# A change to a kernel

A Trainium2 kernel in raw Bass. Each change is traced through the code before it is run; then its result is given, and at the end why.

## The inputs

From the reference program:

~~~python
kernel_name = 'mk_gnn_preln_d1_gnn_r64_351d08'
_drawn_inputs = setup_inputs
def setup_inputs(seed: int=0):
    np.random.seed(seed)
    _w = jnp.asarray
    def _rec_inputs():
        import jax
        import jax.numpy as jnp
        _gk = jax.random.key(seed)
        x = -0.0001006 + 1 * jax.random.normal(jax.random.fold_in(_gk, 1), (100000, 96), jnp.float32)
        src = jax.random.randint(jax.random.fold_in(_gk, 2), (25000,), 0, 100000, jnp.int32)
        dst = jax.random.randint(jax.random.fold_in(_gk, 3), (25000,), 0, 100000, jnp.int32)
        _o = jnp.argsort(dst, stable=True)
        src = src[_o]
        dst = dst[_o]
        edge_attr_64 = 0.000189758 + 1.00013 * jax.random.normal(jax.random.fold_in(_gk, 11), (25000, 64), jnp.float32)
        return (x, src, dst, edge_attr_64)
    x, src, dst, edge_attr_64 = _rec_inputs()
    def _L0_gnn_setup():
        import jax, jax.numpy as jnp
        import numpy as np
        N, E = (50000, 12500)
        NODE_DIM, EDGE_DIM = (96, 64)
        IN_DIM = 2 * NODE_DIM + EDGE_DIM
        key = jax.random.key(seed)
        k = jax.random.split(key, 7)
        h = jax.random.normal(k[0], (N, NODE_DIM), dtype=jnp.float32)
        edge_index = jax.random.randint(k[1], (2, E), 0, N, dtype=jnp.int64)
        edge_attr = jax.random.normal(k[2], (E, EDGE_DIM), dtype=jnp.float32)
        s = 1.0 / np.sqrt(IN_DIM)
        W_e = jax.random.uniform(k[3], (IN_DIM, NODE_DIM), jnp.float32, -s, s)
        b_e = jax.random.uniform(k[4], (NODE_DIM,), jnp.float32, -s, s)
        W_n = jax.random.uniform(k[5], (IN_DIM, NODE_DIM), jnp.float32, -s, s)
        b_n = jax.random.uniform(k[6], (NODE_DIM,), jnp.float32, -s, s)
        return {'h': h, 'edge_index': edge_index, 'edge_attr': edge_attr, 'W_e': W_e, 'b_e': b_e, 'W_n': W_n, 'b_n': b_n}
    _L0_gnn_all = _L0_gnn_setup()
    _L0_gnn_in = {k: v for k, v in _L0_gnn_all.items() if k in ('W_e', 'b_e', 'W_n', 'b_n')}
    del _L0_gnn_all
    return {'x': x, 'src': src, 'dst': dst, 'edge_attr_64': edge_attr_64, 'L0_gnn_W_e': _L0_gnn_in['W_e'], 'L0_gnn_b_e': _L0_gnn_in['b_e'], 'L0_gnn_W_n': _L0_gnn_in['W_n'], 'L0_gnn_b_n': _L0_gnn_in['b_n']}
def setup_inputs(seed=0):
    import zlib
    import numpy as np
    out = dict(_drawn_inputs(seed))
    spreads = {}
    factors = {'L0_gnn_b_e': 28.764, 'L0_gnn_b_n': 21.866}
    for name, (base, spread) in spreads.items():
        noise = np.random.default_rng([zlib.crc32(name.encode()), seed]).standard_normal(out[name].shape)
        drawn = base * np.exp(spread * noise) if base else spread * noise
        out[name] = jnp.asarray(drawn.astype(out[name].dtype))
    for name, factor in factors.items():
        out[name] = (out[name] * factor).astype(out[name].dtype)
    return out
~~~

## The kernel

This version passes the check below. Parts that the changes do not touch are left out, as marked.

~~~python
import concourse.bass as bass
from concourse import mybir
from contextlib import ExitStack
FP32 = mybir.dt.float32
I32 = mybir.dt.int32
ALU = mybir.AluOpType
ACT = mybir.ActivationFunctionType
AX = mybir.AxisListType
P = 128
NODES, D = 100000, 96
EDGES, DE = 25000, 64
IN = 2 * D + DE
TILES = -(-EDGES // P)
TB = 4
STEPS = TILES // TB
LAST_EDGES = EDGES - (TILES - 1) * P
# ... lines 17 to 24 stand in the diff
SLACK = AHEAD * CHUNK - (TB - 1) * (CHUNK // TB)
assert STEPS * TB == TILES and OUTER * NS + 1 == STEPS and STEPS * CHUNK >= NODES > (STEPS - 1) * CHUNK
def build(nc, x, src, dst, edge_attr, w_e, b_e, w_n, b_n, out, count_table):
    ctx = ExitStack()
    with ctx:
        def sb(name, shape, dt=FP32):
            return ctx.enter_context(nc.sbuf_tensor(name, shape, dt))
        def pb(name, shape):
            return ctx.enter_context(nc.psum_tensor(name, shape, FP32))
        def sem(name):
            return ctx.enter_context(nc.semaphore(name))
        def sems(name):
            return [sem(f"{name}{u}") for u in range(NS)]
        ident = sb("ident", [P, P])
        ones = sb("ones", [P, P])
        later = sb("later", [P, P])
        weights = sb("weights", [P, 2, 2 * D])
        bias = sb("bias", [1, 2 * D])
# ... lines 43 to 52 left out
        violations = sb("violations", [P, 1])
        skip = sb("skip", [P, 1])
        flag = sb("flag", [P, 1], I32)
        dst_col = sb("dst_col", [P, 1 + TILES])
        next_col = sb("next_col", [P, TILES])
        gather_f = sb("gather_f", [P, TILES + (NS - 1) * TB, 2])
        scatter_f = sb("scatter_f", [P, TILES])
        gather_idx = [sb(f"gather_idx{u}", [P, TB, 2], I32) for u in range(NS)]
        scatter_idx = [sb(f"scatter_idx{u}", [P, TB], I32) for u in range(NS)]
        node_x = [sb(f"node_x{u}", [P, R, D]) for u in range(NS)]
        node_out = [sb(f"node_out{u}", [P, R, D]) for u in range(NS)]
# ... lines 64 to 70 stand in the diff
        stats = sb("stats", [P, ROWS, 6])
        half_diff = sb("half_diff", [P, ROWS])
        mean2 = [sb(f"mean2_{u}", [P, ROWS]) for u in range(NS)]
        sq_sum = sb("sq_sum", [P, ROWS])
        diff_sq = sb("diff_sq", [P, ROWS])
        var96 = sb("var96", [P, ROWS])
        log_var = sb("log_var", [P, ROWS])
        rough = sb("rough", [P, ROWS])
# ... lines 79 to 98 stand in the diff
        r_mask = sb("r_mask", [P, 1])
        r_count = sb("r_count", [P, 1])
        r_count_new = sb("r_count_new", [P, 1])
        r_inv = sb("r_inv", [P, 1])
# ... lines 103 to 118 stand in the diff
        s_prep = sem("s_prep")
        s_cols = sem("s_cols")
        s_cols_out = sem("s_cols_out")
        s_viol = sem("s_viol")
        s_viol_ps = sem("s_viol_ps")
        s_flag = sem("s_flag")
        s_ones = sem("s_ones")
        node_loaded = sems("node_loaded")
        edge_loaded = sems("edge_loaded")
        across_loaded = sems("across_loaded")
        gathered = sems("gathered")
        node_stored = sems("node_stored")
        scattered = sems("scattered")
        gather_idx_ready = sem("gather_idx_ready")
        stats_done = sem("stats_done")
        parts_done = sem("parts_done")
        diff_sq_done = sem("diff_sq_done")
        var_done = sem("var_done")
        log_var_done = sem("log_var_done")
        rough_done = sem("rough_done")
        newton1_done = sem("newton1_done")
        newton2_done = sem("newton2_done")
# ... lines 141 to 158 stand in the diff
        sum_done = sem("sum_done")
        count_done = sem("count_done")
        inv_done = sem("inv_done")
        final_done = sem("final_done")
        pool_go = sem("pool_go")
        r_zeroed = sem("r_zeroed")
        r_written = sem("r_written")
        r_diag_done = sem("r_diag_done")
        r_across_done = sem("r_across_done")
        r_same_done = sem("r_same_done")
        r_later_done = sem("r_later_done")
        r_sum_done = sem("r_sum_done")
# ... lines 171 to 177 left out
        def steps(eng, step, tail, peeled=1):
            for i in range(NS * peeled):
                step(i, i // NS, i % NS)
            with eng.Fori(peeled, OUTER) as o:
                for u in range(NS):
                    step(o * NS + u, o, u)
            for i in range(STEPS - 1, STEPS + tail):
                step(i, i // NS, i % NS)
        def back(i, o, u, n):
            return i - n, o - (1 if n % NS > u else 0) - n // NS, (u - n) % NS
        def runs_step(i):
            return not isinstance(i, int) or 0 <= i < STEPS
        def wait(eng, semaphore, value):
            if not isinstance(value, int) or value > 0:
                eng.wait_ge(semaphore, value)
        def chunk_of(t, i):
            if isinstance(i, int):
                first = min(i * CHUNK, NODES - CHUNK)
                return t[first:first + CHUNK, :].rearrange("(p r) d -> p r d", p=P)
            v = t[0:(STEPS - 1) * CHUNK, :].rearrange("(c p r) d -> c p r d", p=P, r=R)
            return v[bass.ds(i, 1), :, :, :].rearrange("a p r d -> (a p) r d")
        WHOLE = (STEPS - 1) * TB * P
        @block.sync
        def _(sp):
            sp.wait_ge(s_pad, 1)
            half = P * P
            full = (TILES - 1) * P
            for n, (t, shift_by) in enumerate(((dst, 0), (dst, 1), (src, 0))):
                sp.dma_start(index_rows[:, n, 0, :], t[shift_by:shift_by + half].rearrange("(t e) -> t e", e=P)).then_inc(s_load, 16)
                sp.dma_start(index_rows[0:TILES - 1 - P, n, 1, :],
                             t[half + shift_by:full + shift_by].rearrange("(t e) -> t e", e=P)).then_inc(s_load, 16)
                k = LAST_EDGES - shift_by
                sp.dma_start(index_rows[TILES - 1 - P:TILES - P, n, 1, 0:k],
                             t[full + shift_by:EDGES].rearrange("(a e) -> a e", a=1)).then_inc(s_load, 16)
            def step(i, o, u):
                j, oj, uj = back(i, o, u, NS)
                if runs_step(j):
                    wait(sp, node_sum_done, j + 1)
                    if isinstance(j, int) and j == STEPS - 1:
                        sp.wait_ge(node_stored[(j - 1) % NS], 16 * ((j - 1) // NS + 1))
                    sp.dma_start(chunk_of(out, j), node_out[uj][:, :, :]).then_inc(node_stored[uj], 16)
                if runs_step(i):
                    sp.dma_start(node_x[u][:, :, :], chunk_of(x, i)).then_inc(node_loaded[u], 16)
                    wait(sp, trans_done[1], i - NS + 1)
                    wait(sp, same_done, i - NS + 1)
                    if isinstance(i, int) and i == STEPS - 1:
                        t0, m = WHOLE, (TB - 1) * P
                        sp.dma_start(concat[u][:, 0:TB - 1, 2 * D:IN],
                                     edge_attr[t0:t0 + m, :].rearrange("(t p) f -> p t f", p=P)).then_inc(edge_loaded[u], 16)
                        sp.dma_start(concat[u][0:LAST_EDGES, TB - 1, 2 * D:IN],
                                     edge_attr[t0 + m:EDGES, :]).then_inc(edge_loaded[u], 16)
                        a = dst_across[u][:, :, :].rearrange("p t e -> p (t e)")
                        sp.dma_start(a[:, 0:EDGES - t0], dst[t0:EDGES].partition_broadcast(P)).then_inc(across_loaded[u], 16)
                    else:
                        ev = edge_attr[0:WHOLE, :].rearrange("(b t p) f -> b p t f", t=TB, p=P)
                        dv = dst[0:WHOLE].rearrange("(b e) -> b e", e=TB * P)
                        if isinstance(i, int):
# ... lines 235 to 238 left out
                        sp.dma_start(concat[u][:, :, 2 * D:IN], e_src).then_inc(edge_loaded[u], 16)
                        sp.dma_start(dst_across[u][:, :, :].rearrange("p t e -> p (t e)"),
                                     d_src.partition_broadcast(P)).then_inc(across_loaded[u], 16)
            steps(sp, step, NS)
            for u in range(NS):
                sp.wait_ge(node_stored[u], 16 * ((STEPS - 1 - u) // NS + 1))
        @block.gpsimd
        def _(pool):
            nc.gpsimd.memset(ident[:, :], 0.0).then_inc(s_const, 1)
            nc.gpsimd.memset(ones[:, :], 1.0).then_inc(s_const, 1)
            for b in range(2):
                nc.gpsimd.iota(limit_i[:, b:b + 1], pattern=[[0, 1]], base=(CHUNK // TB) * P * b + SLACK,
                               channel_multiplier=CHUNK // TB).then_inc(s_const, 1)
            pool.wait_ge(s_const, 4)
            nc.gpsimd.affine_select(out=ident[:, :], in_=ident[:, :], compare_op=ALU.not_equal, fill=1.0, base=0,
                                    pattern=[[-1, P]], channel_multiplier=1).then_inc(s_const, 1)
            nc.gpsimd.affine_select(out=later[:, :], in_=ones[:, :], compare_op=ALU.is_gt, fill=0.0, base=0,
                                    pattern=[[-1, P]], channel_multiplier=1).then_inc(s_const, 1)
            def step(i, o, u):
                if runs_step(i):
                    wait(pool, gather_idx_ready, i + 1)
                    wait(pool, base_done, i - NS + 1)
                    pool.sem_inc(pool_go, 1)
                    for t in range(TB):
                        for side in range(2):
                            nc.gpsimd.indirect_dma_start(
# ... lines 265 to 275 stand in the diff
                    pool.sem_inc(pool_go, 1)
                    for t in range(TB):
                        nc.gpsimd.indirect_dma_start(
# ... lines 279 to 292 stand in the diff
                    nc.gpsimd.indirect_dma_start(out=r_count[:, :], out_offset=None, in_=count_table,
                                                 in_offset=bass.IndirectOffsetOnAxis(ap=r_gather[:, :], axis=0)
                                                 ).then_inc(r_gathered, 16)
                    pool.wait_ge(r_new_done, t + 1)
                    pool.sem_inc(pool_go, 1)
                    nc.gpsimd.indirect_dma_start(out=count_table, in_=r_count_new[:, :], in_offset=None,
                                                 out_offset=bass.IndirectOffsetOnAxis(ap=r_scatter[:, :], axis=0),
                                                 bounds_check=NODES - 1, oob_is_err=False).then_inc(r_written, 16)
                    pool.wait_ge(r_written, t * 16 + 32)
                with pool.Fori(0, TILES) as t:
                    pool.wait_ge(r_idx_done, t + TILES + 1)
                    pool.sem_inc(pool_go, 1)
                    nc.gpsimd.indirect_dma_start(out=r_count[:, :], out_offset=None, in_=count_table,
# ... lines 306 to 309 left out
                                                 ).then_inc(r_gathered, 16)
                    pool.wait_ge(r_new_done, t + TILES + 1)
                    pool.sem_inc(pool_go, 1)
                    nc.gpsimd.indirect_dma_start(out=out, in_=r_row_new[:, :], in_offset=None,
                                                 out_offset=bass.IndirectOffsetOnAxis(ap=r_scatter[:, :], axis=0),
                                                 bounds_check=NODES - 1, oob_is_err=False).then_inc(r_written, 16)
                    pool.wait_ge(r_written, t * 16 + 16 * TILES + 32)
        @block.scalar
        def _(act):
            for n, w in enumerate((w_e, w_n)):
# ... lines 320 to 365 stand in the diff
            nc.vector.memset(index_rows[:, 2, :, :], 0).then_inc(s_pad, 1)
            nc.vector.memset(dst_col[:, 0:1], -1.0).then_inc(s_pad, 1)
            nc.vector.memset(gather_f[:, TILES:, :], 0.0)
            nc.vector.memset(messages[:, :, D:D + 1], 1.0).then_inc(s_ones, 1)
            dve.wait_ge(s_load, 16 * 13)
            dve.wait_ge(s_const, 6)
            chain = [0]
            def link(ins):
                chain[0] += 1
                ins.then_inc(s_prep, 1)
                dve.wait_ge(s_prep, chain[0])
            nc.vector.tensor_copy(limit[:, :], limit_i[:, :])
            link(nc.vector.tensor_copy(index_rows_f[:, :, :, :], index_rows[:, :, :, :]))
            dst_r, next_r = index_rows_f[:, 0, :, :], index_rows_f[:, 1, :, :]
            nc.vector.tensor_tensor(broken[:, :, :], dst_r, next_r, ALU.is_gt)
            link(nc.vector.tensor_scalar(real[:, :, :], dst_r, PAD, None, ALU.is_lt))
            for b in range(2):
                last = nc.vector.scalar_tensor_tensor(out=ahead[:, b, :], in0=dst_r[:, b, :], scalar=limit[:, b:b + 1],
                                                      in1=real[:, b, :], op0=ALU.is_ge, op1=ALU.mult)
            link(nc.vector.tensor_tensor(runs[:, :], dst_r[:, :, 0], dst_r[:, :, P - 1], ALU.is_equal))
            link(nc.vector.tensor_tensor(broken[:, :, :], broken[:, :, :], ahead[:, :, :], ALU.add))
            link(nc.vector.tensor_tensor(runs[:, :], runs[:, :], real[:, :, 0], ALU.mult))
            nc.vector.tensor_reduce(broken_sum[:, :], broken[:, :, :], AX.XY, ALU.add)
            link(nc.vector.tensor_reduce(runs_sum[:, :], runs[:, :], AX.X, ALU.add))
            nc.vector.tensor_tensor(violations[:, :], broken_sum[:, :], runs_sum[:, :], ALU.add).then_inc(s_viol, 1)
            cols = cols_ps[:, :, :].rearrange("p b e -> p (b e)")
            dve.wait_ge(s_cols, 1)
            nc.vector.tensor_copy(dst_col[:, 1:1 + TILES], cols[:, 0:TILES]).then_inc(s_cols_out, 1)
            dve.wait_ge(s_cols_out, 1)
            nc.vector.tensor_scalar(gather_f[:, 0:TILES, 1], dst_col[:, 1:1 + TILES], float(NODES - 1), None, ALU.min)
# ... lines 396 to 402 stand in the diff
            link(nc.vector.tensor_scalar(next_col[:, :], next_col[:, :], skip[:, 0:1], PAD, ALU.max, ALU.mult))
            link(nc.vector.tensor_tensor(scatter_f[:, :], next_col[:, :], dst_col[:, 1:1 + TILES], ALU.add))
            def gather_columns(i, u):
                cols4 = bass.ds(i * TB, TB) if not isinstance(i, int) else slice(i * TB, (i + 1) * TB)
                nc.vector.tensor_copy(gather_idx[u][:, :, :], gather_f[:, cols4, :]).then_inc(gather_idx_ready, 1)
            for u in range(NS):
                gather_columns(u, u)
            def tiles_of(i, first=0):
                if isinstance(i, int):
# ... lines 412 to 417 stand in the diff
                    if not isinstance(n, int) or n < STEPS:
                        gather_columns(n, u)
                    for r in range(2 * TB):
                        nc.vector.bn_stats(stats[:, r, :], edge_x[u][:, r // 2, r % 2, :])
                    dve.wait_ge(node_loaded[u], o * 16 + 16)
                    for r in range(R):
                        last = nc.vector.bn_stats(stats[:, 2 * TB + r, :], node_x[u][:, r, :])
                    last.then_inc(stats_done, 1)
                    wait(dve, stats_done, i + 1)
                    nc.vector.tensor_tensor(half_diff[:, :], stats[:, :, 1], stats[:, :, 4], ALU.subtract).then_inc(parts_done, 1)
                    nc.vector.scalar_tensor_tensor(out=sq_sum[:, :], in0=stats[:, :, 2], scalar=D * EPS, in1=stats[:, :, 5],
                                                   op0=ALU.add, op1=ALU.add).then_inc(parts_done, 1)
                    nc.vector.tensor_tensor(mean2[u][:, :], stats[:, :, 1], stats[:, :, 4], ALU.add).then_inc(parts_done, 1)
                    wait(dve, parts_done, i * 3 + 3)
                    nc.vector.tensor_tensor(diff_sq[:, :], half_diff[:, :], half_diff[:, :], ALU.mult).then_inc(diff_sq_done, 1)
# ... lines 433 to 498 stand in the diff
                dve.wait_ge(r_mask_done, n * 2 + 2)
# ... lines 500 to 506 stand in the diff
                    nc.vector.tensor_tensor(r_count_new[:, :], r_count[:, :], r_ps[:, D:D + 1], ALU.add).then_inc(r_new_done, 1)
                with dve.Fori(0, TILES) as t:
                    tile_indices(t, t + TILES)
                    dve.wait_ge(r_gathered, t * 32 + 16 * TILES + 32)
                    nc.vector.tensor_scalar(r_count_new[:, :], r_count[:, :], 1.0, None, ALU.max).then_inc(r_clamped, 1)
                    dve.wait_ge(r_clamped, t + 1)
                    nc.vector.reciprocal(r_inv[:, :], r_count_new[:, :]).then_inc(r_inv_done, 1)
                    dve.wait_ge(r_inv_done, t + 1)
                    nc.vector.scalar_tensor_tensor(out=r_row_new[:, :], in0=r_ps[:, 0:D], scalar=r_inv[:, 0:1], in1=r_row[:, :],
                                                   op0=ALU.mult, op1=ALU.add).then_inc(r_new_done, 1)
        @block.tensor
        def _(pe):
            pe.wait_ge(s_const, 6)
            pe.wait_ge(s_prep, 1)
            for n, row in enumerate((0, 1, 2)):
                if n:
                    pe.wait_ge(s_cols_out, n)
                nc.tensor.transpose(cols_ps[:, 0, :], index_rows_f[:, row, 0, :], ident[:, :])
# ... lines 525 to 557 stand in the diff
                    wait(pe, final_done, j)
                    for t in range(TB):
                        if isinstance(j, int):
                            cur, prev = messages[:, j * TB + t, :], messages[:, max(j * TB + t - 1, 0), :]
                        else:
                            cur = messages[:, bass.ds(j * TB + t, 1), :].rearrange("p a c -> p (a c)")
                            prev = messages[:, bass.ds(j * TB + (t - 1), 1), :].rearrange("p a c -> p (a c)")
# ... lines 565 to 580 stand in the diff
                with pe.Fori(0, TILES) as t:
                    tile_sums(t, t + TILES)
_INS = ["x", "src", "dst", "edge_attr_64", "L0_gnn_W_e", "L0_gnn_b_e", "L0_gnn_W_n", "L0_gnn_b_n"]
def kernel(**inputs):
    import numpy as _np
    import concourse.bacc as _bacc
    from concourse import mybir as _mybir
    from concourse.bass_utils import run_bass_kernel_spmd as _run
    nc = _bacc.Bacc("TRN2", target_bir_lowering=False, num_devices=1)
    arrays, args = {}, []
# ... lines 591 to 594 left out
    out = nc.dram_tensor("out", (NODES, D), FP32, kind="ExternalOutput").ap()
    count_table = nc.dram_tensor("count_table", (NODES, 1), FP32, kind="Internal").ap()
    build(nc, *args, out, count_table)
    return _run(nc, [arrays], core_ids=[0]).results[0]["out"]
~~~

## The check

Each version is built for the chip and then run in the instruction-level simulator with its race detector on. The run must end, and the outputs must be finite and agree with the reference within bounds. A version can fail by a data race, a semaphore race, a deadlock, NaN or inf, wrong values, a read of memory that it has not written, or a refusal by the build. The simulator fills memory that was never written with NaN and refuses most reads of bytes that still belong to an earlier tile. The race detector takes semaphore waits and drains, with what follows from them, as order. Queue order serves between TensorE's matmuls and transposes, except in the row-tile case below; on another engine it does not order a compute instruction's write after an earlier compute instruction's read, whatever the distance. It also counts as data races, when nothing orders them, two engines on one PSUM bank and 32-partition quadrant, reads included; two matmuls from different row tiles of one tiling mode into one bank and quadrant; and two Pool instructions in which different Q7 cores both read or both write the same 16 partitions, the cores being counted from each operand's start partition. A wait on an engine's compute instruction covers its earlier compute instructions. Most reads of SBUF or PSUM bytes last written under another tensor's name are refused, padding included.

## Change 1, to the kernel above

~~~diff
--- before.py
+++ after.py
@@ -17,8 +17,9 @@
 R = 16
 CHUNK = P * R
 ROWS = 2 * TB + R
-NS = 3
+NS = 4
 OUTER = (STEPS - 1) // NS
+BY_DVE = 5
 PAD = float(1 << 20)
 AHEAD = 2
 EPS = 1e-5
@@ -64,7 +65,7 @@
         edge_x = [sb(f"edge_x{u}", [P, TB, 2, D]) for u in range(NS)]
         concat = [sb(f"concat{u}", [P, TB, IN]) for u in range(NS)]
         dst_across = [sb(f"dst_across{u}", [P, TB, P], I32) for u in range(NS)]
-        base = [sb(f"base{u}", [P, TB, D]) for u in range(NS)]
+        base = [sb(f"base{u}", [P, TB, D]) for u in range(2)]
         final = [sb(f"final{u}", [P, TB, D]) for u in range(NS)]
         rstd = [sb(f"rstd{u}", [P, ROWS]) for u in range(NS)]
         shift = [sb(f"shift{u}", [P, ROWS]) for u in range(NS)]
@@ -79,20 +80,19 @@
         rough_sq = sb("rough_sq", [P, ROWS])
         correction = sb("correction", [P, ROWS])
         concat_t = sb("concat_t", [P, 2, 2, 2, P])
-        relu_n = sb("relu_n", [P, TB, D])
-        exp_both = sb("exp_both", [P, TB, 2 * D])
-        log_n = sb("log_n", [P, TB, D])
-        gate_den = sb("gate_den", [P, TB, D])
+        magnitude = sb("magnitude", [P, TB, 2 * D])
+        log1p = sb("log1p", [P, TB, 2 * D])
+        log_gate = sb("log_gate", [P, TB, D])
         gate = sb("gate", [P, TB, D])
         softplus = sb("softplus", [P, TB, D])
         same = sb("same", [P, 2, TB, P])
         count = sb("count", [P, TB])
         inv_count = sb("inv_count", [P, TB])
         messages = sb("messages", [P, TILES, D + 1])
-        zeros = sb("zeros", [80, NODES // 80])
-        diag = sb("diag", [P, P])
-        r_same = sb("r_same", [P, P])
-        r_later = sb("r_later", [P, P])
+        zeros = node_x[0][0:80, :, :].rearrange("p r d -> p (r d)")[:, 0:NODES // 80]
+        diag = same[:, 0, 0, :]
+        r_same = same[:, 0, 1, :]
+        r_later = same[:, 0, 2, :]
         r_gather = sb("r_gather", [P, 1], I32)
         r_scatter = sb("r_scatter", [P, 1], I32)
         r_gather_f = sb("r_gather_f", [P, 1])
@@ -103,16 +103,11 @@
         r_row = sb("r_row", [P, D])
         r_row_new = sb("r_row_new", [P, D])
         trans_ps = [pb(f"trans_ps{h}", [P, 2, 2, P]) for h in range(2)]
-        z_ps = pb("z_ps", [P, 2, 512])
+        z_ps = [pb(f"z_ps{v}", [P, TB, 256]) for v in range(2)]
         sum_ps = pb("sum_ps", [P, TB, D + 1])
-        cols_ps = pb("cols_ps", [P, 2, P])
-        r_ps = pb("r_ps", [P, 2 * P])
-        z_v = [z_ps[:, b, 0:2 * 2 * D].rearrange("p (j c) -> p j c", j=2) for b in range(2)]
-        z_all = z_ps[:, :, 0:4 * D].rearrange("p b (j c) -> p b j c", j=2)
-        def z4(a, b):
-            return z_all[:, :, :, a:b]
-        def as4(ap):
-            return ap.rearrange("p (b j) c -> p b j c", b=2)
+        side_ps = pb("side_ps", [P, 512])
+        cols_ps = side_ps[:, 0:2 * P].rearrange("p (b e) -> p b e", b=2)
+        r_ps = side_ps[:, 2 * P:4 * P]
         s_const = sem("s_const")
         s_load = sem("s_load")
         s_pad = sem("s_pad")
@@ -141,18 +136,18 @@
         rstd_done = sem("rstd_done")
         shift_done = sem("shift_done")
         edge_norm_done = sem("edge_norm_done")
+        dve_norm_done = sem("dve_norm_done")
         node_norm_done = sem("node_norm_done")
         base_done = sem("base_done")
         node_sum_done = sem("node_sum_done")
         trans_done = [sem(f"trans_done{h}") for h in range(2)]
         trans_out = [sem(f"trans_out{h}") for h in range(2)]
         z_done = sem("z_done")
-        relu_done = sem("relu_done")
-        abs_done = sem("abs_done")
-        exp_done = sem("exp_done")
-        log_done = sem("log_done")
+        magnitude_done = sem("magnitude_done")
+        decay_done = sem("decay_done")
+        log1p_done = sem("log1p_done")
+        log_gate_done = sem("log_gate_done")
         softplus_done = sem("softplus_done")
-        gate_den_done = sem("gate_den_done")
         gate_done = sem("gate_done")
         message_done = sem("message_done")
         same_done = sem("same_done")
@@ -265,11 +260,11 @@
                                 out=edge_x[u][:, t, side, :], out_offset=None, in_=x,
                                 in_offset=bass.IndirectOffsetOnAxis(ap=gather_idx[u][:, t, side:side + 1], axis=0),
                             ).then_inc(gathered[u], 16)
-                lag = NS + AHEAD
+                lag = NS + 2
                 j, oj, uj = back(i, o, u, lag)
                 if runs_step(j):
                     wait(pool, final_done, j + 1)
-                    for n in range(NS):
+                    for n in range(AHEAD + 1 if isinstance(j, int) and j == 0 else 1):
                         c, oc, uc = back(i, o, u, lag - AHEAD + n)
                         if runs_step(c):
                             pool.wait_ge(node_stored[uc], oc * 16 + 16)
@@ -279,14 +274,14 @@
                             out=out, in_=final[uj][:, t, :], in_offset=None,
                             out_offset=bass.IndirectOffsetOnAxis(ap=scatter_idx[uj][:, t:t + 1], axis=0),
                             bounds_check=NODES - 1, oob_is_err=False).then_inc(scattered[uj], 16)
-            steps(pool, step, NS + AHEAD, peeled=2)
+            steps(pool, step, NS + 2, peeled=2)
             for u in range(NS):
                 pool.wait_ge(scattered[u], 16 * TB * ((STEPS - 1 - u) // NS + 1))
             pool.wait_ge(s_flag, 1)
             bad = pool.value_load(flag[0:1, 0:1], min_val=0, max_val=1)
             with pool.If(bad != 0):
                 pool.wait_ge(r_zeroed, 1)
-                pool.dma_start(count_table.rearrange("(p n) a -> p (n a)", p=80), zeros[:, :]).then_inc(r_written, 16)
+                pool.dma_start(count_table.rearrange("(p n) a -> p (n a)", p=80), zeros).then_inc(r_written, 16)
                 with pool.Fori(0, TILES) as t:
                     pool.wait_ge(r_idx_done, t + 1)
                     pool.sem_inc(pool_go, 1)
@@ -320,46 +315,53 @@
                 act.dma_start(weights[:, :, n * D:(n + 1) * D], w.rearrange("(b p) d -> p b d", p=P)).then_inc(s_load, 16)
             for n, b in enumerate((b_e, b_n)):
                 act.dma_start(bias[:, n * D:(n + 1) * D], b.rearrange("(a d) -> a d", a=1)).then_inc(s_load, 16)
-            def norm_nodes(i, o, u, lo, hi):
-                last = None
+            nc.scalar.preload_act_table_set("natural_log_exp_and_others")
+            def norm_nodes(u, lo, hi):
                 for r in range(lo, hi):
                     c = 2 * TB + r
                     last = nc.scalar.activation(node_out[u][:, r, :], node_x[u][:, r, :], ACT.Relu,
                                                 bias=shift[u][:, c:c + 1], scale=rstd[u][:, c:c + 1])
                 return last
             def step(i, o, u):
+                j, oj, uj = back(i, o, u, 2)
+                if runs_step(j):
+                    wait(act, z_done, j + 1)
+                    wait(act, log1p_done, j)
+                    nc.scalar.activation(magnitude[:, :, :], z_ps[uj % 2][:, :, 0:2 * D], ACT.Abs).then_inc(magnitude_done, 1)
+                    wait(act, magnitude_done, j + 1)
+                    nc.scalar.activation(magnitude[:, :, :], magnitude[:, :, :], ACT.Exp, scale=-1.0).then_inc(decay_done, 1)
+                    wait(act, decay_done, j + 1)
+                    wait(act, softplus_done, j)
+                    nc.scalar.activation(log1p[:, :, :], magnitude[:, :, :], ACT.Ln, bias=1.0).then_inc(log1p_done, 1)
+                k, ok, uk = back(i, o, u, 1)
+                if runs_step(k):
+                    wait(act, shift_done, k + 1)
+                    wait(act, trans_done[1], k - NS + 1)
+                    wait(act, base_done, k - NS + 1)
+                    for t in range(TB):
+                        for side in range(2):
+                            c = 2 * t + side
+                            last = nc.scalar.activation(concat[uk][:, t, side * D:(side + 1) * D], edge_x[uk][:, t, side, :],
+                                                        ACT.Relu, bias=shift[uk][:, c:c + 1], scale=rstd[uk][:, c:c + 1])
+                    last.then_inc(edge_norm_done, 1)
+                    wait(act, node_stored[uk], ok * 16)
+                    norm_nodes(uk, 0, 4)
+                if runs_step(j):
+                    wait(act, log_gate_done, j + 1)
+                    wait(act, message_done, j)
+                    nc.scalar.activation(gate[:, :, :], log_gate[:, :, :], ACT.Exp).then_inc(gate_done, 1)
+                if runs_step(k):
+                    for h in range(2):
+                        wait(act, trans_done[h], k + 1)
+                        wait(act, z_done, k)
+                        nc.scalar.activation(concat_t[:, h, :, :, :], trans_ps[h][:, :, :, :], ACT.Copy).then_inc(trans_out[h], 1)
+                    norm_nodes(uk, 4, R - BY_DVE).then_inc(node_norm_done, 1)
                 if runs_step(i):
                     wait(act, var_done, i + 1)
                     nc.scalar.activation(log_var[:, :], var96[:, :], ACT.Ln, scale=1.0 / D).then_inc(log_var_done, 1)
                     wait(act, log_var_done, i + 1)
                     nc.scalar.activation(rough[:, :], log_var[:, :], ACT.Exp, scale=-0.5).then_inc(rough_done, 1)
-                j, oj, uj = back(i, o, u, 1)
-                if runs_step(j):
-                    wait(act, z_done, j + 1)
-                    wait(act, softplus_done, j)
-                    nc.scalar.activation(as4(relu_n[:, :, :]), z4(D, 2 * D), ACT.Relu).then_inc(relu_done, 1)
-                    nc.scalar.activation(z4(D, 2 * D), z4(D, 2 * D), ACT.Abs).then_inc(abs_done, 1)
-                    wait(act, abs_done, j + 1)
-                    wait(act, gate_den_done, j)
-                    nc.scalar.activation(as4(exp_both[:, :, :]), z4(0, 2 * D), ACT.Exp, scale=-1.0).then_inc(exp_done, 1)
-                    wait(act, exp_done, j + 1)
-                    nc.scalar.activation(log_n[:, :, :], exp_both[:, :, D:2 * D], ACT.Ln, bias=1.0).then_inc(log_done, 1)
-                if runs_step(i):
-                    wait(act, shift_done, i + 1)
-                    wait(act, trans_done[1], i - NS + 1)
-                    for t in range(TB):
-                        for side in range(2):
-                            c = 2 * t + side
-                            last = nc.scalar.activation(concat[u][:, t, side * D:(side + 1) * D], edge_x[u][:, t, side, :],
-                                                        ACT.Relu, bias=shift[u][:, c:c + 1], scale=rstd[u][:, c:c + 1])
-                    last.then_inc(edge_norm_done, 1)
-                    wait(act, node_stored[u], o * 16)
-                    norm_nodes(i, o, u, 0, R // 2)
-                    for h in range(2):
-                        wait(act, trans_done[h], i + 1)
-                        nc.scalar.activation(concat_t[:, h, :, :, :], trans_ps[h][:, :, :, :], ACT.Copy).then_inc(trans_out[h], 1)
-                    norm_nodes(i, o, u, R // 2, R).then_inc(node_norm_done, 1)
-            steps(act, step, 1)
+            steps(act, step, 2, peeled=2)
         @block.vector
         def _(dve):
             nc.vector.memset(index_rows[:, 0:2, :, :], int(PAD))
@@ -396,7 +398,8 @@
             dve.wait_ge(s_cols, 2)
             nc.vector.tensor_tensor(next_col[:, :], dst_col[:, 1:1 + TILES], cols[:, 0:TILES], ALU.is_equal).then_inc(s_cols_out, 1)
             dve.wait_ge(s_cols, 3)
-            link(nc.vector.tensor_copy(gather_f[:, 0:TILES, 0], cols[:, 0:TILES]))
+            nc.vector.tensor_copy(gather_f[:, 0:TILES, 0], cols[:, 0:TILES]).then_inc(s_cols_out, 1)
+            dve.wait_ge(s_cols_out, 3)
             dve.wait_ge(s_viol_ps, 1)
             link(nc.vector.tensor_scalar(skip[:, :], r_ps[:, 0:1], 0.5, None, ALU.is_gt))
             nc.vector.tensor_copy(flag[:, :], skip[:, :]).then_inc(s_flag, 1)
@@ -412,6 +415,48 @@
                     return slice(i * TB + first, i * TB + first + TB)
                 return bass.ds(i * TB + first, TB)
             def step(i, o, u):
+                k, ok, uk = back(i, o, u, 1)
+                j, oj, uj = back(i, o, u, 2)
+                if runs_step(k):
+                    wait(dve, rough_done, k + 1)
+                    nc.vector.tensor_tensor(rough_sq[:, :], rough[:, :], rough[:, :], ALU.mult).then_inc(newton1_done, 1)
+                    wait(dve, newton1_done, k + 1)
+                    nc.vector.scalar_tensor_tensor(out=correction[:, :], in0=rough_sq[:, :], scalar=-0.5 / D, in1=var96[:, :],
+                                                   op0=ALU.mult, op1=ALU.mult).then_inc(newton2_done, 1)
+                    wait(dve, newton2_done, k + 1)
+                    wait(dve, node_norm_done, k - NS + 1)
+                    nc.vector.scalar_tensor_tensor(out=rstd[uk][:, :], in0=correction[:, :], scalar=1.5, in1=rough[:, :],
+                                                   op0=ALU.add, op1=ALU.mult).then_inc(rstd_done, 1)
+                    wait(dve, rstd_done, k + 1)
+                    nc.vector.scalar_tensor_tensor(out=shift[uk][:, :], in0=mean2[uk][:, :], scalar=-0.5, in1=rstd[uk][:, :],
+                                                   op0=ALU.mult, op1=ALU.mult).then_inc(shift_done, 1)
+                if runs_step(j):
+                    wait(dve, final_done, j - 1)
+                    wait(dve, edge_norm_done, j + 1)
+                    nc.vector.tensor_tensor(base[uj % 2][:, :, :], edge_x[uj][:, :, 1, :], concat[uj][:, :, D:2 * D],
+                                            ALU.add).then_inc(base_done, 1)
+                    wait(dve, node_norm_done, j + 1)
+                    wait(dve, dve_norm_done, j + 1)
+                    nc.vector.scalar_tensor_tensor(out=node_out[uj][:, :, :], in0=node_out[uj][:, :, :], scalar=0.0,
+                                                   in1=node_x[uj][:, :, :], op0=ALU.max, op1=ALU.add).then_inc(node_sum_done, 1)
+                if runs_step(k):
+                    wait(dve, shift_done, k + 1)
+                    wait(dve, node_stored[uk], ok * 16)
+                    for r in range(R - BY_DVE, R):
+                        c = 2 * TB + r
+                        last = nc.vector.tensor_scalar(node_out[uk][:, r, :], node_x[uk][:, r, :], rstd[uk][:, c:c + 1],
+                                                       shift[uk][:, c:c + 1], ALU.mult, ALU.add)
+                    last.then_inc(dve_norm_done, 1)
+                if runs_step(j):
+                    wait(dve, log1p_done, j + 1)
+                    wait(dve, gate_done, j)
+                    wait(dve, message_done, j)
+                    nc.vector.scalar_tensor_tensor(out=log_gate[:, :, :], in0=z_ps[uj % 2][:, :, 0:D], scalar=0.0,
+                                                   in1=log1p[:, :, 0:D], op0=ALU.min, op1=ALU.subtract
+                                                   ).then_inc(log_gate_done, 1)
+                    nc.vector.scalar_tensor_tensor(out=softplus[:, :, :], in0=z_ps[uj % 2][:, :, D:2 * D], scalar=0.0,
+                                                   in1=log1p[:, :, D:2 * D], op0=ALU.max, op1=ALU.add
+                                                   ).then_inc(softplus_done, 1)
                 if runs_step(i):
                     dve.wait_ge(gathered[u], o * (16 * 2 * TB) + 16 * 2 * TB)
                     n = i + NS
@@ -433,66 +478,40 @@
                     wait(dve, diff_sq_done, i + 1)
                     nc.vector.scalar_tensor_tensor(out=var96[:, :], in0=diff_sq[:, :], scalar=D / 4.0, in1=sq_sum[:, :],
                                                    op0=ALU.mult, op1=ALU.add).then_inc(var_done, 1)
-                j, oj, uj = back(i, o, u, 2)
-                if runs_step(j):
-                    wait(dve, sum_done, j + 1)
+                m, om, um = back(i, o, u, 3)
+                if runs_step(m):
+                    wait(dve, sum_done, m + 1)
                     nc.vector.tensor_scalar(count[:, :], sum_ps[:, :, D], 1.0, None, ALU.max).then_inc(count_done, 1)
-                    wait(dve, count_done, j + 1)
+                    wait(dve, count_done, m + 1)
                     nc.vector.reciprocal(inv_count[:, :], count[:, :]).then_inc(inv_done, 1)
-                    wait(dve, scattered[uj], oj * (16 * TB))
-                    nc.vector.tensor_copy(scatter_idx[uj][:, :], scatter_f[:, tiles_of(j)])
-                    wait(dve, inv_done, j + 1)
+                    wait(dve, scattered[um], om * (16 * TB))
+                    nc.vector.tensor_copy(scatter_idx[um][:, :], scatter_f[:, tiles_of(m)])
+                    wait(dve, inv_done, m + 1)
                     for t in range(TB):
-                        last = nc.vector.scalar_tensor_tensor(out=final[uj][:, t, :], in0=sum_ps[:, t, 0:D],
-                                                              scalar=inv_count[:, t:t + 1], in1=base[uj][:, t, :],
+                        last = nc.vector.scalar_tensor_tensor(out=final[um][:, t, :], in0=sum_ps[:, t, 0:D],
+                                                              scalar=inv_count[:, t:t + 1], in1=base[um % 2][:, t, :],
                                                               op0=ALU.mult, op1=ALU.add)
                     last.then_inc(final_done, 1)
-                j, oj, uj = back(i, o, u, 1)
-                if runs_step(j):
-                    rounds = oj + 1
-                    wait(dve, across_loaded[uj], rounds * 16)
+                if runs_step(j):
+                    wait(dve, across_loaded[uj], oj * 16 + 16)
                     for prev in range(2):
-                        k = dst_col[:, tiles_of(j, 1 - prev)].unsqueeze(2).to_broadcast([P, TB, P])
-                        last = nc.vector.tensor_tensor(same[:, prev, :, :], dst_across[uj][:, :, :], k, ALU.is_equal)
+                        col = dst_col[:, tiles_of(j, 1 - prev)].unsqueeze(2).to_broadcast([P, TB, P])
+                        last = nc.vector.tensor_tensor(same[:, prev, :, :], dst_across[uj][:, :, :], col, ALU.is_equal)
                     last.then_inc(same_done, 1)
-                if runs_step(i):
-                    wait(dve, rough_done, i + 1)
-                    nc.vector.tensor_tensor(rough_sq[:, :], rough[:, :], rough[:, :], ALU.mult).then_inc(newton1_done, 1)
-                    wait(dve, newton1_done, i + 1)
-                    nc.vector.scalar_tensor_tensor(out=correction[:, :], in0=rough_sq[:, :], scalar=-0.5 / D, in1=var96[:, :],
-                                                   op0=ALU.mult, op1=ALU.mult).then_inc(newton2_done, 1)
-                    wait(dve, newton2_done, i + 1)
-                    nc.vector.scalar_tensor_tensor(out=rstd[u][:, :], in0=correction[:, :], scalar=1.5, in1=rough[:, :],
-                                                   op0=ALU.add, op1=ALU.mult).then_inc(rstd_done, 1)
-                    wait(dve, rstd_done, i + 1)
-                    nc.vector.scalar_tensor_tensor(out=shift[u][:, :], in0=mean2[u][:, :], scalar=-0.5, in1=rstd[u][:, :],
-                                                   op0=ALU.mult, op1=ALU.mult).then_inc(shift_done, 1)
-                if runs_step(j):
-                    wait(dve, edge_norm_done, j + 1)
-                    nc.vector.tensor_tensor(base[uj][:, :, :], edge_x[uj][:, :, 1, :], concat[uj][:, :, D:2 * D],
-                                            ALU.add).then_inc(base_done, 1)
-                    wait(dve, node_norm_done, j + 1)
-                    nc.vector.tensor_tensor(node_out[uj][:, :, :], node_out[uj][:, :, :], node_x[uj][:, :, :],
-                                            ALU.add).then_inc(node_sum_done, 1)
-                    wait(dve, exp_done, j + 1)
-                    nc.vector.tensor_scalar(gate_den[:, :, :], exp_both[:, :, 0:D], 1.0, None, ALU.add).then_inc(gate_den_done, 1)
-                    wait(dve, gate_den_done, j + 1)
-                    nc.vector.reciprocal(gate[:, :, :], gate_den[:, :, :]).then_inc(gate_done, 1)
-                    wait(dve, log_done, j + 1)
-                    nc.vector.tensor_tensor(softplus[:, :, :], relu_n[:, :, :], log_n[:, :, :], ALU.add).then_inc(softplus_done, 1)
+                    wait(dve, gate_done, j + 1)
                     wait(dve, softplus_done, j + 1)
                     nc.vector.tensor_tensor(messages[:, tiles_of(j), 0:D], gate[:, :, :], softplus[:, :, :],
                                             ALU.mult).then_inc(message_done, 1)
-            steps(dve, step, 2, peeled=2)
+            steps(dve, step, 3, peeled=2)
             bad = dve.value_load(flag[0:1, 0:1], min_val=0, max_val=1)
             def tile_indices(t, n):
                 dst_t = dst_col[:, bass.ds(t + 1, 1)]
                 dve.wait_ge(r_written, n * 16 + 16)
-                nc.vector.tensor_scalar(diag[:, :], ident[:, :], dst_t, None, ALU.mult).then_inc(r_diag_done, 1)
+                nc.vector.tensor_scalar(diag, ident[:, :], dst_t, None, ALU.mult).then_inc(r_diag_done, 1)
                 dve.wait_ge(r_across_done, n + 1)
-                nc.vector.tensor_scalar(r_same[:, :], r_ps[:, P:2 * P], dst_t, None, ALU.is_equal).then_inc(r_same_done, 1)
+                nc.vector.tensor_scalar(r_same, r_ps[:, P:2 * P], dst_t, None, ALU.is_equal).then_inc(r_same_done, 1)
                 dve.wait_ge(r_same_done, n + 1)
-                nc.vector.tensor_tensor(r_later[:, :], r_same[:, :], later[:, :], ALU.mult).then_inc(r_later_done, 1)
+                nc.vector.tensor_tensor(r_later, r_same, later[:, :], ALU.mult).then_inc(r_later_done, 1)
                 dve.wait_ge(r_sum_done, n + 1)
                 nc.vector.tensor_scalar(r_mask[:, :], r_ps[:, D + 1:D + 2], 0.5, PAD, ALU.is_gt, ALU.mult).then_inc(r_mask_done, 1)
                 nc.vector.tensor_scalar(r_gather_f[:, :], dst_t, float(NODES - 1), None, ALU.min).then_inc(r_mask_done, 1)
@@ -500,7 +519,7 @@
                 nc.vector.tensor_copy(r_gather[:, :], r_gather_f[:, :])
                 nc.vector.tensor_tensor(r_scatter[:, :], r_mask[:, :], dst_t, ALU.add).then_inc(r_idx_done, 1)
             with dve.If(bad != 0):
-                nc.vector.memset(zeros[:, :], 0.0).then_inc(r_zeroed, 1)
+                nc.vector.memset(zeros, 0.0).then_inc(r_zeroed, 1)
                 with dve.Fori(0, TILES) as t:
                     tile_indices(t, t)
                     dve.wait_ge(r_gathered, t * 16 + 16)
@@ -525,33 +544,32 @@
                 k = TILES - P
                 nc.tensor.transpose(cols_ps[:, 1, 0:k], index_rows_f[0:k, row, 1, :], ident[0:k, 0:k]).then_inc(s_cols, 1)
             pe.wait_ge(s_viol, 1)
+            pe.wait_ge(s_cols_out, 3)
             nc.tensor.matmul(r_ps[:, 0:1], ones[:, :], violations[:, :], start=True, stop=True).then_inc(s_viol_ps, 1)
             pe.wait_ge(s_ones, 1)
             pe.wait_ge(s_load, 16 * 13)
             def step(i, o, u):
-                if runs_step(i):
-                    wait(pe, edge_norm_done, i + 1)
-                    if isinstance(i, int) and i == STEPS - 1:
-                        pe.wait_ge(edge_loaded[u], o * 16 + 32)
-                    else:
-                        pe.wait_ge(edge_loaded[u], o * 16 + 16)
+                k, ok, uk = back(i, o, u, 1)
+                if runs_step(k):
+                    wait(pe, edge_norm_done, k + 1)
+                    pe.wait_ge(edge_loaded[uk], ok * 16 + (32 if isinstance(k, int) and k == STEPS - 1 else 16))
                     for h in range(2):
-                        wait(pe, trans_out[h], i)
+                        wait(pe, trans_out[h], k)
                         for t in range(2):
                             for b in range(2):
-                                last = nc.tensor.transpose(trans_ps[h][:, t, b, :], concat[u][:, 2 * h + t, b * P:(b + 1) * P],
+                                last = nc.tensor.transpose(trans_ps[h][:, t, b, :], concat[uk][:, 2 * h + t, b * P:(b + 1) * P],
                                                            ident[:, :])
                         last.then_inc(trans_done[h], 1)
-                    wait(pe, exp_done, i)
+                    wait(pe, softplus_done, k - 1)
                     for h in range(2):
-                        wait(pe, trans_out[h], i + 1)
+                        wait(pe, trans_out[h], k + 1)
                         for t in range(2):
-                            z = z_v[h][:, t, :]
+                            z = z_ps[uk % 2][:, 2 * h + t, 0:2 * D]
                             nc.tensor.matmul(z, ones[0:1, :], bias[0:1, :], start=True, stop=False)
                             for b in range(2):
                                 last = nc.tensor.matmul(z, concat_t[:, h, t, b, :], weights[:, b, :], start=False, stop=(b == 1))
                     last.then_inc(z_done, 1)
-                j, oj, uj = back(i, o, u, 1)
+                j, oj, uj = back(i, o, u, 2)
                 if runs_step(j):
                     wait(pe, message_done, j + 1)
                     wait(pe, same_done, j + 1)
@@ -565,16 +583,16 @@
                         nc.tensor.matmul(sum_ps[:, t, :], same[:, 0, t, :], cur, start=True, stop=False)
                         last = nc.tensor.matmul(sum_ps[:, t, :], same[:, 1, t, :], prev, start=False, stop=True)
                     last.then_inc(sum_done, 1)
-            steps(pe, step, 1)
+            steps(pe, step, 2, peeled=2)
             pe.wait_ge(s_flag, 1)
             bad = pe.value_load(flag[0:1, 0:1], min_val=0, max_val=1)
             def tile_sums(t, n):
                 pe.wait_ge(r_diag_done, n + 1)
-                nc.tensor.matmul(r_ps[:, P:2 * P], ones[:, :], diag[:, :], start=True, stop=True).then_inc(r_across_done, 1)
+                nc.tensor.matmul(r_ps[:, P:2 * P], ones[:, :], diag, start=True, stop=True).then_inc(r_across_done, 1)
                 pe.wait_ge(r_later_done, n + 1)
                 m = messages[:, bass.ds(t, 1), :].rearrange("p a c -> p (a c)")
-                nc.tensor.matmul(r_ps[:, 0:D + 1], r_same[:, :], m, start=True, stop=True)
-                nc.tensor.matmul(r_ps[:, D + 1:D + 2], r_later[:, :], ones[:, 0:1], start=True, stop=True).then_inc(r_sum_done, 1)
+                nc.tensor.matmul(r_ps[:, 0:D + 1], r_same, m, start=True, stop=True)
+                nc.tensor.matmul(r_ps[:, D + 1:D + 2], r_later, ones[:, 0:1], start=True, stop=True).then_inc(r_sum_done, 1)
             with pe.If(bad != 0):
                 with pe.Fori(0, TILES) as t:
                     tile_sums(t, t)
~~~

### Trace

**Step 1. The hunks.**
- Constants: `NS` 3→4, so `OUTER` = 48//4 = 12; `BY_DVE = 5`.
- `base`: 2 slots.
- New `magnitude`, `log1p`, `log_gate`; `zeros` aliases `node_x[0]`; `diag`, `r_same`, `r_later` alias `same`.
- PSUM: two `z_ps`; `cols_ps` and `r_ps` share `side_ps`.
- Semaphores renamed, `dve_norm_done` added.
- Pool: `lag = NS + 2`, fewer `node_stored` waits.
- ScalarE: table preload, stages j = i−2, k = i−1, i, `peeled=2`.
- VectorE: third `s_cols_out` increment in place of a `link`; stages k, j, i, m = i−3.
- TensorE: waits `s_cols_out` 3; stages k and j, `peeled=2`.

**Step 2. Counts and space.** TILES = 196, STEPS = 49, OUTER·NS+1 = 49, so the assert holds. With 8 steps peeled, `back` returns an int i only in peeled steps and the static tail; dynamic i runs 8..47, and the smallest wait value, Pool's `final_done` j+1, is 3. Static tail: i=48 gives u=0, o=12.

PSUM: `trans_ps` 2×2048 B, `z_ps` 2×4096 B, `sum_ps` 1552 B, `side_ps` 2048 B. That is 8 banks if allocations are bank-aligned. Each z output is 768 B at offsets 0, 1024, 2048, 3072, inside one bank.

SBUF per slot: `node_x` 6144, `node_out` 6144, `edge_x` 3072, `concat` 4096, `dst_across` 2048, `final` 1536, indices 48, `mean2`/`rstd`/`shift` 288, in all 23,376 B.
- Added: one slot 23,376, and 3072+3072+1536 = 7680 for the new tensors.
- Removed: `base` 1536, `zeros` 5000, three [P,P] tiles 1536, and 1536+3072+1536+1536 = 7680.
- Net growth: 15,304 B.

The printed tensors sum to about 198 KB: slots 93,504, `messages` 76,048, `base` 3072, `concat_t` 4096, `same` 4096, activations 10,752, constants 3840, columns about 4000, stats about 1350, fallback about 800. Correction: that sum is about 201.5 KB. Lines 43 to 52 (`index_rows` and others) are left out, so the total against about 212,992 B cannot be formed.

**Step 3. `side_ps`.** Does the violation matmul meet a VectorE read in the shared bank? The last read of `cols` increments `s_cols_out` to 3, and `pe.wait_ge(s_cols_out, 3)` precedes the matmul. The read of `r_ps[:, 0:1]` waits `s_viol_ps`. The dropped `link` does not disturb `pe.wait_ge(s_prep, 1)`.

**Step 4. Two groups per z bank.** Tile t=0 completes its group (bias start, two accumulates) before tile t=1 starts. The second start clears bits and leaves data. No accumulation is lost.

**Step 5. `z_ps` readers.** For step j ScalarE's Abs reads after `z_done` j+1. VectorE reads after `log1p_done` j+1, which follows the Abs, so the two never share the bank. TensorE writes `z_ps[uk % 2]` for k after `softplus_done` k−1, the last reader of step k−2. With NS even, `uk % 2` equals k % 2. For k=0 and k=1 the wait is skipped and no earlier reader exists.

**Step 6. ScalarE single buffers.**
- `magnitude`: the Abs waits `log1p_done` j.
- `log1p`: waits `softplus_done` j, which covers the earlier `log_gate` read on VectorE.
- `gate`: waits `message_done` j.
- `concat_t`: waits `z_done` k.
- `concat[uk]`: waits `trans_done[1]` and `base_done` at k−3, the readers of step k−4.
- `log_var(i)` and `rough(i)` wait `var_done` i+1. VectorE issues `var96(i)` after waits on `rough_done` i and later increments behind the `rstd` read of `rough(i−1)`. Both overwrites are ordered.

**Step 7. VectorE buffers.**
- `var96(i)` overwrites what `correction(i−1)` read; `wait(dve, newton2_done, k + 1)` orders it.
- `rstd[uk]`/`shift[uk]`: ScalarE readers are covered by `node_norm_done` k−3, own readers by `dve_norm_done` j+1 two steps earlier.
- `base[j % 2]`: in step i, `final(i−3)` comes after `base(i−2)` but uses the other slot. The previous user is `final(j−2)`, issued in step j+1, and `final_done` j−1 is waited.
- `log_gate`, `softplus`: wait `gate_done` j and `message_done` j.
- `node_out` rows 11..15 wait `node_stored[uk]` ok·16; ScalarE writes rows 0..10.
- `count(m)` follows `inv_done` m; `inv_count(m)` follows the `final_done` wait of step i, whose value is j−1 = m, covering `final(m−1)`.

**Step 8. `same`.** Is the write of `same(j)` ordered after TensorE's sum(j−1)? In the same step m = j−1 and `wait(dve, sum_done, m + 1)` comes first. In the tail, i=50 has j=48, m=47, and the same wait runs. `sum_ps` reuse waits `final_done` j.

**Step 9. `node_x[u]` reload.** The sync queue waits `node_sum_done` i−3 before loading. The last reader is the node sum of step i−4, which itself waits `node_norm_done` and `dve_norm_done`. `edge_x` regather waits `base_done` i−3, after `edge_norm_done` and the stats.

**Step 10. Scatter against stores.** lag = 6, so n=0 gives c = i−4 = j+2. The scatter for j=0 waits for chunks 2, 1, 0; each later j adds chunk j+2. For i=8: c=4, oc=1, uc=0, wait 32. For j=47 and j=48, c exceeds 48 and nothing is waited, but chunk 48 was waited at j=46. All chunks up to j+2 are covered cumulatively. Scatters of different steps carry distinct rows through `next_col`.

**Step 11. Semaphore races.** `node_stored[u]` has one DMA in flight: the next store of the slot needs the VectorE wait on the previous. For `scattered[um]` VectorE waits the full round before `final` permits more. For `gathered[u]` the next round needs `base_done`. `edge_loaded[u]` and `across_loaded[u]` reloads follow `trans_done[1]` and `same_done`, which follow the waits on those semaphores.

**Step 12. Deadlock.** VectorE step i waits `scattered` for m−4 = i−7, issued in Pool step i−1. That step needs `gather_idx_ready` i (written in VectorE step i−5), `base_done` i−4, `final_done` i−6, and the store of chunk i−5, whose node sum came in VectorE step i−3. All are earlier. The gather(i) needs `base(i−4)` from step i−2.

Within step i:
- `base(j)` needs ScalarE step i−1.
- `log_gate(j)` needs `log1p(j)`, which needs z(j) from TensorE step i−1.
- ScalarE's edge norm needs `shift(k)`, at the head of VectorE step i.
- TensorE transposes of k follow sum(i−3), which needs `message(i−3)` and `final(i−4)` from VectorE step i−1.
- z(k) needs `softplus(i−3)`.
- `var96(i)` precedes `message(j)`, which needs `gate(j)` and `softplus(j)`.

No cycle appears. No printed line waits on `pool_go`.

**Step 13. Values.** min(z,0) − ln(1+e^−|z|) is log sigmoid; max(z,0) + ln(1+e^−|z|) is softplus. Columns 0:D come from `w_e` for the gate, as before. The node sum applies max 0, giving Relu to the VectorE rows and leaving Relu rows unchanged. `dve_norm` uses two fp32 pointer scalars. Each `scalar_tensor_tensor` takes at most one PSUM tensor input.

**Step 14. Fallback.** The flag needs unsorted dst, a tile of one dst, or dst ≥ 512t + 2560 against a mean near 512(t+1); sorted random inputs give none. The aliased tensors are unused at run time, and their names match the writers.

**Step 15. Forecast.** No printed line yields a race, a cycle or a wrong value. The open risks are build-side: SBUF total, eight exact PSUM banks, and `preload_act_table_set`, about which the Trainium skill does not say. The riskiest new access is the two-slot `base`, closed by `wait(dve, final_done, j - 1)`. A pass is expected.

Verdict before the run: it passes the check (chance of passing: 66 in 100).

### Result

The version passed the check.

## Why change 1 passed

A near version failed with a data race:

~~~text
PsumBankConflict: PSUM bank conflict (core 0): DVE READ(side_ps) and the earlier PE WRITE(side_ps) both use PSUM bank 7, partitions 0-31, and nothing orders them: the earlier instruction is PE instruction #7 and engine DVE is only synchronized with PE instructions through #6.
Prior Instruction I-2783 :  PE Matmult wait:S[s_viol]>=1 out=[dt.float32@side_ps_set+256:[[512, 128], [1, 1]]] in=[dt.float32@violations_set:[[1, 128], [1, 1]], dt.float32@ones_set:[[128, 128], [1, 128]]] start_tensor_calc=True stop_tensor_calc=True tile_size=(128, 128) tile_position=(0, 0)  update:S[s_viol_ps]++1
[cut]
~~~

From that version to this one:

~~~diff
--- before.py
+++ after.py
@@ -399,5 +399,6 @@
             nc.vector.tensor_tensor(next_col[:, :], dst_col[:, 1:1 + TILES], cols[:, 0:TILES], ALU.is_equal).then_inc(s_cols_out, 1)
             dve.wait_ge(s_cols, 3)
-            link(nc.vector.tensor_copy(gather_f[:, 0:TILES, 0], cols[:, 0:TILES]))
+            nc.vector.tensor_copy(gather_f[:, 0:TILES, 0], cols[:, 0:TILES]).then_inc(s_cols_out, 1)
+            dve.wait_ge(s_cols_out, 3)
             dve.wait_ge(s_viol_ps, 1)
             link(nc.vector.tensor_scalar(skip[:, :], r_ps[:, 0:1], 0.5, None, ALU.is_gt))
@@ -431,4 +432,5 @@
                                                    op0=ALU.mult, op1=ALU.mult).then_inc(shift_done, 1)
                 if runs_step(j):
+                    wait(dve, final_done, j - 1)
                     wait(dve, edge_norm_done, j + 1)
                     nc.vector.tensor_tensor(base[uj % 2][:, :, :], edge_x[uj][:, :, 1, :], concat[uj][:, :, D:2 * D],
@@ -449,4 +451,5 @@
                     wait(dve, log1p_done, j + 1)
                     wait(dve, gate_done, j)
+                    wait(dve, message_done, j)
                     nc.vector.scalar_tensor_tensor(out=log_gate[:, :, :], in0=z_ps[uj % 2][:, :, 0:D], scalar=0.0,
                                                    in1=log1p[:, :, 0:D], op0=ALU.min, op1=ALU.subtract
@@ -542,4 +545,5 @@
                 nc.tensor.transpose(cols_ps[:, 1, 0:k], index_rows_f[0:k, row, 1, :], ident[0:k, 0:k]).then_inc(s_cols, 1)
             pe.wait_ge(s_viol, 1)
+            pe.wait_ge(s_cols_out, 3)
             nc.tensor.matmul(r_ps[:, 0:1], ones[:, :], violations[:, :], start=True, stop=True).then_inc(s_viol_ps, 1)
             pe.wait_ge(s_ones, 1)
~~~

The change folds `cols_ps` and `r_ps` into one [P, 512] fp32 tensor, `side_ps`: 2048 B, one bank. The Trainium skill, "PSUM — Partial Sum Buffer", says two engines on one bank and quadrant collide even at disjoint columns, and the check's rule counts that as a data race.

The exposed pair is the violation matmul into `r_ps[:, 0:1]` and VectorE's reads of `cols`. The message names that matmul: I-2783, output at `side_ps_set+256`, waiting only on `s_viol`. VectorE was synchronized through PE instruction #6, the last of the six transposes (`s_cols` 3), and the matmul is #7. The reader is not named; it is likely `tensor_copy(gather_f[:, 0:TILES, 0], cols[:, 0:TILES])`, the read that follows `dve.wait_ge(s_cols, 3)`. In the near version it incremented only `s_prep`, which TensorE waits on at 1, so the matmul could issue straight after the transposes. Before the change the same lines were safe because `cols_ps` and `r_ps` were separate tensors, likely in separate banks, since that version passed the check.

Here that copy raises `s_cols_out` to 3, covering the two earlier reads, and `pe.wait_ge(s_cols_out, 3)` stands before the matmul. The later read of `r_ps[:, 0:1]` waits on `s_viol_ps`. The added lines `wait(dve, final_done, j - 1)` and `wait(dve, message_done, j)` order overwrites of `base` and `softplus`; the message says nothing of those. A run on the chip: not run.

The trace in hindsight. Step 3 decided it, naming `pe.wait_ge(s_cols_out, 3)`.

Step 10 holds: "For j=47 and j=48, c exceeds 48… chunk 48 was waited at j=46". With c = i−4 and j = i−6, c = j+2 is the recount, and `back(i, o, u, lag - AHEAD + n)` gives exactly that. Step 2 is false on the sync queue and in its net growth: `steps(sp, step, NS)` peels only 4 steps, so on the sync queue dynamic i starts at 4 and the smallest wait value is 1, still above zero; and its net growth leaves out `gather_f`, which gains 32 B with `NS`, so the figure is 15,336 B. Step 7 is false at i=51: j=49 does not run, so the `final_done` wait is not made there, and `wait(dve, sum_done, m + 1)` orders `inv_count(48)` after `final(47)` through `wait(pe, final_done, j)`. None of these changes the verdict.

Step 15 ranked the two-slot `base` riskiest; the near run points to `side_ps`. Step 2's SBUF total rested on left-out lines. The result settles SBUF space, the eight banks, `preload_act_table_set` and deadlock for this build. The fallback aliases of step 14 are likely not run.

To carry over. When separate PSUM tensors become column slices of one bank, list every TensorE write and every VectorE or ScalarE access to any slice, prologue included, and for each pair on different engines in one 32-partition quadrant find the waits or drains, with what follows from them, that order it; between two engines disjoint columns give no protection.
